# A change to a kernel

A Trainium2 kernel in raw Bass. Each change is traced through the code before it is run; then its result is given, and at the end why.

## The inputs

From the reference program:

~~~python
kernel_name = 'mk_adj_resnorm_d1_adj_r2_04494c'
_drawn_inputs = setup_inputs
def setup_inputs(seed: int=0):
    np.random.seed(seed)
    _w = jnp.asarray
    def _rec_inputs():
        import jax
        import jax.numpy as jnp
        _gk = jax.random.key(seed)
        x = -0.001003 + 1 * jax.random.normal(jax.random.fold_in(_gk, 1), (4096, 128), jnp.float32)
        _a = jax.random.bernoulli(jax.random.fold_in(_gk, 2), 0.00390625, (4096, 4096))
        adj = _a.astype(jnp.int32)
        return (x, adj)
    x, adj = _rec_inputs()
    def _L0_gnn_setup():
        import jax, jax.numpy as jnp
        import numpy as np
        IN_FEATURES = 128
        OUT_FEATURES = 128
        N_HEADS = 4
        N_HIDDEN = OUT_FEATURES // N_HEADS
        N_NODES = 3072
        SLOPE = 0.01
        MASK_VAL = -9000000000000000.0
        key = jax.random.key(seed)
        k1, k2, k3, k4 = jax.random.split(key, 4)
        h = jax.random.normal(k1, (N_NODES, IN_FEATURES), dtype=jnp.float32)
        adj_mat = jax.random.randint(k2, (N_NODES, N_NODES), 0, 2, dtype=jnp.int32)
        W = jax.random.normal(k3, (IN_FEATURES, N_HIDDEN * N_HEADS), dtype=jnp.float32) * (1.414 * np.sqrt(2.0 / (IN_FEATURES + N_HIDDEN * N_HEADS)))
        a = jax.random.normal(k4, (N_HEADS, 2 * N_HIDDEN, 1), dtype=jnp.float32) * (1.414 * np.sqrt(2.0 / (2 * N_HIDDEN + 1)))
        return {'h': h, 'adj_mat': adj_mat, 'W': W, 'a': a}
    _L0_gnn_all = _L0_gnn_setup()
    _L0_gnn_in = {k: v for k, v in _L0_gnn_all.items() if k in ('W', 'a')}
    del _L0_gnn_all
    return {'x': x, 'adj': adj, 'L0_gnn_W': _L0_gnn_in['W'], 'L0_gnn_a': _L0_gnn_in['a']}
def setup_inputs(seed=0):
    import zlib
    import numpy as np
    out = dict(_drawn_inputs(seed))
    spreads = {}
    factors = {}
    for name, (base, spread) in spreads.items():
        noise = np.random.default_rng([zlib.crc32(name.encode()), seed]).standard_normal(out[name].shape)
        drawn = base * np.exp(spread * noise) if base else spread * noise
        out[name] = jnp.asarray(drawn.astype(out[name].dtype))
    for name, factor in factors.items():
        out[name] = (out[name] * factor).astype(out[name].dtype)
    return out
~~~

## The kernel

This version passes the check below. Lines that stand in the diff are not repeated here, as marked.

~~~python
import concourse.bass as bass
from concourse import mybir
from contextlib import ExitStack
def graph_attention_residual_norm(
    nc: bass.Bass,
    x: bass.AP,
    adj: bass.AP,
    W: bass.AP,
    a: bass.AP,
    score_rows: bass.AP,
    out: bass.AP,
):
    fp32 = mybir.dt.float32
    bf16 = mybir.dt.bfloat16
    fp8 = mybir.dt.float8e4
    i32 = mybir.dt.int32
    u32 = mybir.dt.uint32
    u8 = mybir.dt.uint8
    ALU = mybir.AluOpType
    ACT = mybir.ActivationFunctionType
    AX = mybir.AxisListType
    N, F = x.shape
    H = a.shape[0]
    D = F // H
    K = D + 1
# ... lines 26 to 41 stand in the diff
    BANK = 512
    NB_ACC = NT // PER
    READS = NB_ACC // 2
    DVE_TILES = (1,)
    BY_MATMUL = (0, 1)
    ACT_STORES = tuple(range(0, STEPS, 2))
    CONVERT_SPAN = GROUPS - 8
    DVE_STORE_LAG, ACT_STORE_LAG = 4, 6
    JOIN_AT = 2
    FINISH_AT = (4, 6)
    X_AT = 10
    S4_AFTER = 8
    CONVERT_FIRST = 5
    BIG = float(2 ** 60)
    TINY = float(2.0 ** -100)
# ... lines 57 to 63 stand in the diff
    LATE_STORES = {0: (12, 13), 1: (14,), 2: (15,)}
    def dve_tiles(g):
        return DVE_TILES[g % len(DVE_TILES)]
    def j_by_matmul(g):
        return bool(BY_MATMUL[g % len(BY_MATMUL)])
    def act_stores(k):
        return k < STEPS or k % STEPS in ACT_STORES
    def stores_before(k, by_act):
        return sum(act_stores(i) == by_act for i in range(k))
    act_before = [0]
    dve_before = [0]
# ... lines 75 to 81 stand in the diff
        return ((s % H) * NB_ACC + j) % ACC
    def reads_before(s, j):
        had = [(s0, j0) for s0 in range(s) for j0 in range(NB_ACC) if bank_of(s0, j0) == bank_of(s, j)]
        return had[-1][0] * READS + had[-1][1] // 2 + 1 if had else None
    ctx = ExitStack()
    with ctx:
        def sb(name, shape, dt):
            return ctx.enter_context(nc.sbuf_tensor(name, shape, dt))
        def pb(name, shape, dt):
            return ctx.enter_context(nc.psum_tensor(name, shape, dt))
        def sem(name):
# ... lines 93 to 101 stand in the diff
        heads = sb("heads", [P, NT, H, K], fp32)
        joined = sb("joined", [P, NT, 2, K], fp32)
        y = sb("y", [P, NT, F], fp32)
        rden = sb("rden", [P, NT, H], fp32)
        stats = sb("stats", [P, NT, 6], fp32)
        moments = sb("moments", [P, NT, 2], fp32)
# ... lines 108 to 113 stand in the diff
        avec = sb("avec", [P, H, 2, D], fp32)
        wprod = sb("wprod", [P, H, 2, D], fp32)
        wa = sb("wa", [P, 2, H], fp32)
        wx = sb("wx", [P, H, K], fp32)
        xsum = sb("xsum", [P, XSUMS], fp32)
        sT = sb("sT", [P, N // P, H], fp32)
        t = sb("t", [P, T, H], fp32)
        tneg = sb("tneg", [P, T, H], fp32)
        tbig = sb("tbig", [P, T, H], fp32)
        eA = sb("eA", [P, T, H], fp32)
        eB = sb("eB", [P, T, H], fp32)
        ab = sb("ab", [P, N // P, H, 2], fp32)
        tmax = sb("tmax", [P, H], fp32)
        tcol = sb("tcol", [H, 1], fp32)
# ... lines 128 to 154 stand in the diff
        srow_in = [sem(f"srow_in{i}") for i in range(2)]
        s4_out, y_out = sem("s4_out"), sem("y_out")
        ident_ready, consts_ready = sem("ident_ready"), sem("consts_ready")
        pool_chain = sem("pool_chain")
        dve_chain = sem("dve_chain")
        wx_ready = sem("wx_ready")
        start_filled = sem("start_filled")
        start_read_act = sem("start_read_act")
        start_read_dve = sem("start_read_dve")
# ... lines 164 to 171 stand in the diff
        act_above, dve_above = sem("act_above"), sem("dve_above")
        i_ready, j_ready = sem("i_ready"), sem("j_ready")
        group_summed = sem("group_summed")
# ... lines 175 to 180 stand in the diff
            else:
                eng.wait_ge(start_read_act, u + 1 - sum(v < u for v in VECTOR_READS))
        def was_stored(eng, k):
            eng.wait_ge(stored_act if act_stores(k) else stored_dve, stores_before(k + 1, act_stores(k)))
        block = ctx.enter_context(nc.Block())
        x_tiles = x.rearrange("(b q r) f -> q b (r f)", q=P, r=R)
        x_rows = x.rearrange("(c j p) f -> c p j f", p=P, j=NT)
        out_rows = out.rearrange("(c j p) f -> c p j f", p=P, j=NT)
        @block.sync
        def _(sp):
            sp.dma_start(xq.rearrange("p b r f -> p b (r f)"), x_tiles).then_inc(x_in, 16)
            sp.dma_start(wraw[:, :], W).then_inc(w_in, 16)
            sp.dma_start(avec[:, :, :, :].rearrange("p h k d -> p (h k d)"),
                         a.rearrange("h e o -> (h e o)").partition_broadcast(P)).then_inc(a_in, 16)
            def load_adj(k):
                if k >= 2:
                    sp.wait_ge(rows_converted, k - 1)
                n, half = k // 2, k % 2
                sp.dma_start(adj_rows[:, k % 2, :],
                             adj[n * P:(n + 1) * P, half * HALF:(half + 1) * HALF]).then_inc(adj_in[k % 2], 16)
# ... lines 201 to 208 stand in the diff
                load_adj(k)
            start_was_read(sp, U_ST - 1)
            sp.dma_start(score_rows, s4).then_inc(s4_out, 16)
            load_adj(S4_AFTER)
            sp.wait_ge(s4_out, 16)
            load_srow(0)
            load_srow(1)
            sp.dma_start(y[:, :, :], x_rows[0]).then_inc(y_in, 16)
# ... lines 217 to 224 stand in the diff
                    if CONVERT_AT[i] == gc and k < NCH * STEPS:
                        load_adj(k)
                if gc == X_AT and c:
                    sp.wait_ge(y_normed, c)
                    sp.dma_start(out_rows[c - 1], y[:, :, :]).then_inc(y_out, 16)
                    sp.wait_ge(y_out, 16 * c)
                    sp.dma_start(y[:, :, :], x_rows[c]).then_inc(y_in, 16)
            sp.wait_ge(y_normed, NCH)
            sp.dma_start(out_rows[NCH - 1], y[:, :, :]).then_inc(y_out, 16)
            sp.wait_ge(y_out, 16 * NCH)
        @block.gpsimd
        def _(pool):
            made = [0]
            def link(ins):
                made[0] += 1
                ins.then_inc(pool_chain, 1)
                pool.wait_ge(pool_chain, made[0])
# ... lines 242 to 267 stand in the diff
                pool.tensor_tensor(rstd[:, :], rstd[:, :], power[:, :], ALU.pow).then_inc(rstd_ready, 1)
        @block.scalar
# ... lines 270 to 287 stand in the diff
                    store_edges(p // 4)
                    store_edges(p // 4 + 1)
# ... lines 290 to 318 stand in the diff
                    if STORE_AT[i] == gc and act_stores(STEPS + i):
                        store_edges((c + 1) * STEPS + i)
        @block.vector
        def _(dve):
            made = [0]
            def link(ins):
                made[0] += 1
                ins.then_inc(dve_chain, 1)
                dve.wait_ge(dve_chain, made[0])
            def convert(k):
                dve.wait_ge(adj_in[k % 2], 16 * (k // 2 + 1))
                if k >= 2:
                    dve.wait_ge(words_turned, k - 1)
                nc.vector.tensor_scalar(edge_rows[:, k % 2, :], adj_rows[:, k % 2, :], 0.0, EDGE,
# ... lines 333 to 346 stand in the diff
            w3 = wraw[:, :].rearrange("p (h d) -> p h d", h=H)
            link(nc.vector.tensor_tensor(wprod[:, :, :, :], w3.unsqueeze(2).broadcast_to([P, H, 2, D]),
                                         avec[:, :, :, :], ALU.mult))
            link(nc.vector.tensor_reduce(wa[:, :, :].rearrange("p k h -> p h k"), wprod[:, :, :, :], AX.X, ALU.add))
            nc.vector.tensor_copy(wx[:, :, 0:D], w3)
            nc.vector.tensor_copy(wx[:, :, D:K], wa[:, 1, :].unsqueeze(2)).then_inc(wx_ready, 1)
            for k in range(CONVERT_FIRST):
                convert(k)
            start_was_read(dve, U_MEAN - 1)
            link(nc.vector.tensor_copy(t[:, :, :], h1[:, :, :, D]))
            nc.vector.tensor_reduce(tmax[:, :], t[:, :, :].rearrange("p t h -> p h t"), AX.X,
                                    ALU.max).then_inc(tmax_ready, 1)
            nc.vector.memset(h1[:, :, :, D], 1.0)
            dve.wait_ge(consts_ready, 1)
            dve.wait_ge(start_filled, U_MEAN + 1)
# ... lines 362 to 369 stand in the diff
                                    ALU.mult).then_inc(tdiag_ready, 1)
# ... lines 371 to 376 stand in the diff
            dve.wait_ge(start_read_dve, len(VECTOR_READS))
            for to in (eA, eB):
                last = nc.vector.tensor_tensor(to[:, :, :], t[:, :, :],
                                               tall[:, :].unsqueeze(1).broadcast_to([P, T, H]), ALU.subtract)
            last.then_inc(exp_in, 1)
            start_was_read(dve, U_ST)
            link(nc.vector.tensor_tensor(sT[:, :, :], sT[:, :, :],
                                         tall[:, :].unsqueeze(1).broadcast_to([P, N // P, H]), ALU.add))
            nc.vector.tensor_scalar(ab[:, :, :, 0], sT[:, :, :], 0.99, 0.0, ALU.mult, ALU.min)
# ... lines 386 to 418 stand in the diff
                    dve.wait_ge(stored_act, stores_before(STEPS * (c + 1), True))
                    if c and stores_before(STEPS * (c + 1), False):
                        dve.wait_ge(stored_dve, stores_before(STEPS * (c + 1), False))
                if g == 0:
                    dve.wait_ge(a_split, H)
                    dve.wait_ge(b_split, H)
                if g >= ISLOTS:
                    dve.wait_ge(group_summed, g - ISLOTS + 1)
                nc.vector.scalar_tensor_tensor(imat[:, g % ISLOTS, :].bitcast(u32),
                                               above[:, g % CSLOTS, :].bitcast(u32), I_SHIFT,
# ... lines 429 to 435 stand in the diff
                    dve.wait_ge(group_summed, j_groups[n - JSLOTS] + 1)
                nc.vector.tensor_tensor(jmat[:, n % JSLOTS, :].bitcast(u32), imat[:, g % ISLOTS, :].bitcast(u32),
# ... lines 438 to 444 stand in the diff
                    nc.vector.tensor_reduce(joined[:, i * NT // READS:(i + 1) * NT // READS, :, :], view, AX.X,
                                            ALU.add).then_inc(sums_read, 1)
                dve.wait_ge(sums_read, (s + 1) * READS)
                if s == 0:
                    dve.wait_ge(exp_done, 3)
                rows = ab[:, c * NT:(c + 1) * NT, h, :]
                link(nc.vector.tensor_tensor(joined[:, :, :, :], joined[:, :, :, :],
                                             rows.unsqueeze(3).broadcast_to([P, NT, 2, K]), ALU.mult))
                link(nc.vector.tensor_tensor(heads[:, :, h, :], joined[:, :, 0, :], joined[:, :, 1, :], ALU.add))
            def finish(c, part):
                if part == 0:
                    link(nc.vector.reciprocal(rden[:, :, :], heads[:, :, :, D]))
                    link(nc.vector.tensor_tensor(heads[:, :, :, 0:D], heads[:, :, :, 0:D],
                                                 rden[:, :, :].unsqueeze(3).broadcast_to([P, NT, H, D]), ALU.mult))
                    dve.wait_ge(y_in, 16 * (c + 1))
                    y4 = y[:, :, :].rearrange("p j (h d) -> p j h d", h=H)
                    link(nc.vector.tensor_tensor(y4, y4, heads[:, :, :, 0:D], ALU.add))
                    for j in range(NT):
                        last = nc.vector.bn_stats(stats[:, j, :], y[:, j, :])
                    link(last)
                    for j in range(NT):
                        last = nc.vector.bn_aggr(moments[:, j, :], stats[:, j, :])
                    last.then_inc(moments_ready, 1)
                else:
                    dve.wait_ge(rstd_ready, c + 1)
                    for j in range(NT):
                        last = nc.vector.tensor_scalar(y[:, j, :], y[:, j, :], moments[:, j, 0:1], rstd[:, j:j + 1],
                                                       ALU.subtract, ALU.mult)
# ... lines 473 to 479 stand in the diff
                for i in range(STEPS if c + 1 < NCH else 0):
                    if STORE_AT[i] == gc and not act_stores(STEPS + i):
                        store_edges((c + 1) * STEPS + i)
                    if CONVERT_AT[i] == gc:
                        convert((c + 1) * STEPS + i)
                if b == JOIN_AT and s:
                    join(s - 1)
                if not j_by_matmul(g):
                    make_j(g)
                if c and gc in FINISH_AT:
                    finish(c - 1, FINISH_AT.index(gc))
            join(NCH * H - 1)
            finish(NCH - 1, 0)
            finish(NCH - 1, 1)
        @block.tensor
        def _(pe):
            def turn_words(k):
                pe.wait_ge(rows_converted, k + 1)
                if k >= 2:
# ... lines 499 to 506 stand in the diff
                    start_was_read(pe, u - ACC)
# ... lines 508 to 528 stand in the diff
            nc.tensor.matmul(free_bank(U_MEAN)[0:XSUMS, 0:H * K], xsum[:, :],
                             wx[:, :, :].rearrange("p h k -> p (h k)"), start=True, stop=True).then_inc(start_filled, 1)
# ... lines 531 to 558 stand in the diff
                if not j_by_matmul(g):
                    pe.wait_ge(j_ready, j_before[g + 1])
                for j in range(NT):
                    bank = bank_of(s, j // PER)
                    if b == 0 and j % PER == 0:
                        had = reads_before(s, j // PER)
                        if had:
                            pe.wait_ge(sums_read, had)
                        nc.tensor.matmul(acc[:, bank, :, :], ones[:, :],
# ... lines 568 to 576 stand in the diff
                                             skip_group_check=True)
                            j_m = edges[:, c % 2, b, cols].bitcast(fp8)
                        else:
                            nc.tensor.matmul(to[:, 0:KP], i_m, weights[:, k, h, 0:KP], start=False, stop=False,
# ... lines 581 to 587 stand in the diff
    import concourse.bacc as bacc
    from concourse.bass_utils import run_bass_kernel_spmd
    nc = bacc.Bacc("TRN2", target_bir_lowering=False, num_devices=1)
    arrays = {"x": x, "adj": adj, "W": L0_gnn_W, "a": L0_gnn_a}
    arrays = {name: np.ascontiguousarray(value) for name, value in arrays.items()}
    args = [nc.dram_tensor(name, v.shape, mybir.dt.from_np(v.dtype), kind="ExternalInput").ap()
            for name, v in arrays.items()]
    heads = arrays["a"].shape[0]
    rows, features = arrays["x"].shape
    score_rows = nc.dram_tensor("score_rows", (heads, rows), mybir.dt.float32, kind="Internal").ap()
    out = nc.dram_tensor("out", (rows, features), mybir.dt.float32, kind="ExternalOutput").ap()
    graph_attention_residual_norm(nc, *args, score_rows, out)
    r = run_bass_kernel_spmd(nc, [arrays], core_ids=[0])
    return r.results[0]["out"]
~~~

## The check

Each version is built for the chip and then run in the instruction-level simulator with its race detector on. The run must end, and the outputs must be finite and agree with the reference within bounds. A version can fail by a data race, a semaphore race, a deadlock, NaN or inf, wrong values, a read of memory that it has not written, or a refusal by the build. The simulator fills memory that was never written with NaN and refuses most reads of bytes that still belong to an earlier tile.

## Change 1, to the kernel above

~~~diff
--- before.py
+++ after.py
@@ -26,16 +26,19 @@
     PARTS = 3
     KP = PARTS * K
     P = 128
-    R = 4
+    R = 2
     B = N // (P * R)
     T = B * R
+    GT = 4
+    GB = GT // R
+    G = T // GT
     CH = 1024
     NCH = N // CH
     NT = CH // P
     HB = B // 2
     HALF = N // 2
     STEPS = 2 * NT
-    GROUPS = H * B
+    GROUPS = H * G
     ALLG = NCH * GROUPS
     ACC = 6
     PER = 2
@@ -57,7 +60,7 @@
     EPS = 1e-5
     CSLOTS, ISLOTS, JSLOTS = 4, 3, 3
     EDGE, I_SHIFT = -0.125, 5
-    XSUMS = B
+    XSUMS = N // BANK
     CONVERT_AT = [i * CONVERT_SPAN // (STEPS - 1) for i in range(STEPS)]
     TURN_AT = [at + 1 for at in CONVERT_AT]
     STORE_AT = [at + (ACT_STORE_LAG if i in ACT_STORES else DVE_STORE_LAG) for i, at in enumerate(CONVERT_AT)]
@@ -75,7 +78,7 @@
     j_groups = [g for g in range(ALLG) if not j_by_matmul(g)]
     j_before = [0]
     for g in range(ALLG):
-        act_before.append(act_before[-1] + R - dve_tiles(g))
+        act_before.append(act_before[-1] + GT - dve_tiles(g))
         dve_before.append(dve_before[-1] + dve_tiles(g))
         j_before.append(j_before[-1] + (not j_by_matmul(g)))
     def bank_of(s, j):
@@ -93,9 +96,9 @@
             return ctx.enter_context(nc.semaphore(name))
         adj_rows = sb("adj_rows", [P, 2, HALF], i32)
         edge_rows = sb("edge_rows", [P, 2, HALF], fp8)
-        edges = sb("edges", [P, 2, B, CH * R], u8)
-        above = sb("above", [P, CSLOTS, CH * R], u8)
-        ij = sb("ij", [P, ISLOTS + JSLOTS, CH * R], u8)
+        edges = sb("edges", [P, 2, G, GB * CH * R], u8)
+        above = sb("above", [P, CSLOTS, GB * CH * R], u8)
+        ij = sb("ij", [P, ISLOTS + JSLOTS, GB * CH * R], u8)
         imat, jmat = ij[:, 0:ISLOTS, :], ij[:, ISLOTS:, :]
         weights = sb("weights", [P, T + 1, H, 2 * KP], bf16)
         srow = sb("srow", [P, 2, CH], fp32)
@@ -108,6 +111,7 @@
         rstd = sb("rstd", [P, NT], fp32)
         power = sb("power", [P, NT], fp32)
         ident = sb("ident", [P, P], fp32)
+        ident16 = sb("ident16", [P, P], bf16)
         ones = sb("ones", [P, P], bf16)
         onesf = sb("onesf", [H, P], fp32)
         wraw = sb("wraw", [P, F], fp32)
@@ -128,27 +132,40 @@
         tdiag = sb("tdiag", [H, H], fp32)
         tall = sb("tall", [P, H], fp32)
         meanw = sb("meanw", [P, H, K], fp32)
-        split_a = sb("split_a", [P, T + 1, K], fp32)
+        split = sb("split", [P, T * K], fp32)
         ij32 = ij[:, :, :].rearrange("p s c -> p (s c)").bitcast(fp32)
         h1 = ij32[:, 0:T * H * K].rearrange("p (t h k) -> p t h k", t=T, h=H)
-        split_b = ij32[:, T * H * K:T * H * K + (T + 1) * K].rearrange("p (t k) -> p t k", k=K)
-        early = edges[:, 1, :, :].rearrange("p b c -> p (b c)").bitcast(fp32)
+        late_above = above[:, CSLOTS - 3:, :].rearrange("p s c -> p (s c)").bitcast(fp32)[:, 0:2 * T * K].rearrange(
+            "p (z c) -> p z c", z=2)
+        def split_a(h):
+            return late_above[:, h % 2, :].rearrange("p (t k) -> p t k", k=K)
+        def split_b(h):
+            at = (split[:, :], ij32[:, T * H * K:T * H * K + T * K])[h % 2]
+            return at.rearrange("p (t k) -> p t k", k=K)
+        def part_of(h, side, part):
+            return weights[:, 0:T, h, side * KP + part * K:side * KP + (part + 1) * K]
+        early = edges[:, 1, :, :].rearrange("p g c -> p (g c)").bitcast(fp32)
         xq = early[:, 0:T * F].rearrange("p (b r f) -> p b r f", b=B, r=R)
         xT = early[:, T * F:2 * T * F]
         s4 = early[0:H, 0:N]
         acc_all = pb("acc_all", [P, ACC, PER, BANK // PER], fp32)
         acc = acc_all[:, :, :, 0:2 * KP]
-        tr = [pb(f"tr{i}", [P, BANK], fp32) for i in range(2)]
+        tr = [pb(f"tr{i}", [P, 2 * BANK], bf16) for i in range(2)]
+        def columns(i, j):
+            first = (i // R) * CH * R + i % R
+            if j is None:
+                return slice(first, first + CH * R - R + 1, R)
+            return slice(first + j * P * R, first + (j + 1) * P * R - R + 1, R)
         def start_bank(u):
             return acc_all[:, u % ACC, :, :].rearrange("p j c -> p (j c)")
         U_XT = 0
-        U_PROJ = U_XT + B
+        U_PROJ = U_XT + N // BANK
         U_MEAN = U_PROJ + T // 2
         U_TMAX = U_MEAN + 1
-        U_S4 = U_TMAX + 1
+        U_TALL = U_TMAX + 1
+        U_S4 = U_TALL + 1
         U_ST = U_S4 + N // BANK
-        U_TALL = U_ST + 1
-        U_ALL = U_TALL + 1
+        U_ALL = U_ST + 1
         VECTOR_READS = (U_MEAN, U_TMAX, U_TALL)
         x_in, w_in, a_in, y_in = sem("x_in"), sem("w_in"), sem("a_in"), sem("y_in")
         adj_in = [sem(f"adj_in{i}") for i in range(2)]
@@ -164,8 +181,13 @@
         tmax_ready, tdiag_ready = sem("tmax_ready"), sem("tdiag_ready")
         t_ready = sem("t_ready")
         exp_in, exp_done = sem("exp_in"), sem("exp_done")
-        mean_ready = sem("mean_ready")
+        a_residual1, a_residual2 = sem("a_residual1"), sem("a_residual2")
+        b_product = sem("b_product")
+        b_residual1, b_residual2 = sem("b_residual1"), sem("b_residual2")
+        b_high = sem("b_high")
+        a_middle, b_middle = sem("a_middle"), sem("b_middle")
         a_split, b_split = sem("a_split"), sem("b_split")
+        mean_split = sem("mean_split")
         rows_converted = sem("rows_converted")
         words_turned = sem("words_turned")
         stored_act, stored_dve = sem("stored_act"), sem("stored_dve")
@@ -175,6 +197,10 @@
         sums_read = sem("sums_read")
         rden_ready, added = sem("rden_ready"), sem("added")
         moments_ready, rstd_ready, y_normed = sem("moments_ready"), sem("rstd_ready"), sem("y_normed")
+        def store_place(k):
+            c, n, half = k // STEPS, k // 2 % NT, k % 2
+            blocks = edges[:, c % 2, :, :].rearrange("p g (b x) -> p (g b) x", b=GB)
+            return blocks[:, half * HB:(half + 1) * HB, n * P * R:(n + 1) * P * R]
         def start_was_read(eng, u):
             if u in VECTOR_READS:
                 eng.wait_ge(start_read_dve, sum(v <= u for v in VECTOR_READS))
@@ -201,8 +227,8 @@
             def load_srow(s):
                 c, h = s // H, s % H
                 if s >= 2:
-                    sp.wait_ge(act_above, act_before[(s - 1) * B])
-                    sp.wait_ge(dve_above, dve_before[(s - 1) * B])
+                    sp.wait_ge(act_above, act_before[(s - 1) * G])
+                    sp.wait_ge(dve_above, dve_before[(s - 1) * G])
                 sp.dma_start(srow[:, s % 2, :],
                              score_rows[h, c * CH:(c + 1) * CH].partition_broadcast(P)).then_inc(srow_in[s % 2], 16)
             for k in range(S4_AFTER):
@@ -217,8 +243,8 @@
             for k in range(S4_AFTER + 1, STEPS + 2):
                 load_adj(k)
             for g in range(ALLG):
-                c, gc, s = g // GROUPS, g % GROUPS, g // B
-                if g % B == 0 and s >= 1 and s + 1 < NCH * H:
+                c, gc, s = g // GROUPS, g % GROUPS, g // G
+                if g % G == 0 and s >= 1 and s + 1 < NCH * H:
                     load_srow(s + 1)
                 for i in range(STEPS):
                     k = (c + 1) * STEPS + i + 2
@@ -242,26 +268,25 @@
             link(pool.memset(ident[:, :], 0.0))
             pool.affine_select(out=ident[:, :], in_=ident[:, :], compare_op=ALU.not_equal, fill=1.0,
                                base=0, pattern=[[-1, P]], channel_multiplier=1).then_inc(ident_ready, 1)
+            pool.wait_ge(ident_ready, 1)
+            link(pool.tensor_copy(ident16[:, :], ident[:, :]))
             link(pool.memset(ones[:, :], 1.0))
             link(pool.memset(power[:, :], -0.5))
             link(pool.memset(meanw[:, :, :], 0.0))
             pool.memset(onesf[:, :], 1.0).then_inc(consts_ready, 1)
             pool.wait_ge(exp_done, 2)
             link(pool.tensor_scalar(eB[:, :, :], eB[:, :, :], -1.0, 0.0, ALU.mult, ALU.add))
-            for h in range(H):
-                w = weights[:, :, h, KP:2 * KP].rearrange("p t (c k) -> p t c k", k=K)
-                if h:
-                    pool.wait_ge(b_split, h)
-                link(pool.tensor_tensor(split_b[:, 0:T, :], h1[:, :, h, :],
-                                        eB[:, :, h:h + 1].broadcast_to([P, T, K]), ALU.mult))
-                if h == 0:
-                    pool.wait_ge(mean_ready, 1)
-                link(pool.tensor_copy(split_b[:, T, :], meanw[:, h, :]))
-                link(pool.tensor_copy(w[:, :, 0, :], split_b))
-                link(pool.tensor_tensor(split_b, split_b, w[:, :, 0, :], ALU.subtract))
-                link(pool.tensor_copy(w[:, :, 1, :], split_b))
-                link(pool.tensor_tensor(split_b, split_b, w[:, :, 1, :], ALU.subtract))
-                pool.tensor_copy(w[:, :, 2, :], split_b).then_inc(b_split, 1)
+            for pair in range(0, H, 2):
+                for h in (pair, pair + 1):
+                    if h >= 2:
+                        pool.wait_ge(b_split, h - 1)
+                    pool.tensor_tensor(split_b(h), h1[:, :, h, :],
+                                       eB[:, :, h:h + 1].broadcast_to([P, T, K]), ALU.mult).then_inc(b_product, 1)
+                for part in range(2):
+                    for h in (pair, pair + 1):
+                        pool.wait_ge((b_high, b_middle)[part], h + 1)
+                        pool.tensor_tensor(split_b(h), split_b(h), part_of(h, 1, part),
+                                           ALU.subtract).then_inc((b_residual1, b_residual2)[part], 1)
             for c in range(NCH):
                 pool.wait_ge(moments_ready, c + 1)
                 link(pool.tensor_scalar(rstd[:, :], moments[:, :, 1], 1.0, EPS, ALU.mult, ALU.add))
@@ -270,18 +295,18 @@
         def _(act):
             def store_edges(k):
                 act.wait_ge(words_turned, k + 1)
-                c, n, half = k // STEPS, k // 2 % NT, k % 2
+                c = k // STEPS
                 if k == STEPS + min(ACT_STORES, default=0):
                     act.wait_ge(start_filled, U_ALL)
                     act.wait_ge(s4_out, 16)
                 if c >= 2:
                     act.wait_ge(group_summed, (c - 1) * GROUPS)
-                to = edges[:, c % 2, half * HB:(half + 1) * HB, n * P * R:(n + 1) * P * R].bitcast(fp32)
-                act.copy(to, tr[k % 2][:, :].rearrange("p (b n) -> p b n", b=HB)).then_inc(stored_act, 1)
-            for k in range(B):
+                act.copy(store_place(k).bitcast(fp32), tr[k % 2][:, :].bitcast(fp32).rearrange("p (b n) -> p b n", b=HB)
+                         ).then_inc(stored_act, 1)
+            for k in range(N // BANK):
                 act.wait_ge(start_filled, U_XT + k + 1)
-                nc.scalar.activation(xT[:, k * BANK:(k + 1) * BANK].rearrange("f (q r) -> f r q", r=R),
-                                     start_bank(U_XT + k).rearrange("f (r q) -> f r q", r=R), ACT.Identity,
+                nc.scalar.activation(xT[:, k * BANK:(k + 1) * BANK].rearrange("f (b q r) -> f b r q", b=GB, r=R),
+                                     start_bank(U_XT + k).rearrange("f (b r q) -> f b r q", b=GB, r=R), ACT.Identity,
                                      accum_out=xsum[:, k:k + 1]).then_inc(start_read_act, 1)
             for p in range(T // 2):
                 if p % 8 == 0:
@@ -290,29 +315,46 @@
                 act.wait_ge(start_filled, U_PROJ + p + 1)
                 act.copy(h1[:, 2 * p:2 * p + 2, :, :].rearrange("p t h k -> p (t h k)"),
                          start_bank(U_PROJ + p)[:, 0:2 * H * K]).then_inc(start_read_act, 1)
+            act.wait_ge(exp_in, 1)
+            nc.scalar.activation(eA[:, :, :], eA[:, :, :], ACT.Exp).then_inc(exp_done, 1)
+            nc.scalar.activation(eB[:, :, :], eB[:, :, :], ACT.Exp, scale=0.01).then_inc(exp_done, 1)
             for k in range(N // BANK):
                 act.wait_ge(start_filled, U_S4 + k + 1)
                 act.copy(s4[:, k * BANK:(k + 1) * BANK], start_bank(U_S4 + k)[0:H, :]).then_inc(start_read_act, 1)
+                if k % 4 == 3:
+                    store_edges(4 + k // 2 - 1)
+                    store_edges(4 + k // 2)
             act.wait_ge(start_filled, U_ST + 1)
             act.copy(sT[:, :, :].rearrange("p i h -> p (i h)"),
                      start_bank(U_ST)[:, 0:(N // P) * H]).then_inc(start_read_act, 1)
-            act.wait_ge(exp_in, 1)
-            nc.scalar.activation(eA[:, :, :], eA[:, :, :], ACT.Exp).then_inc(exp_done, 1)
-            nc.scalar.activation(eB[:, :, :], eB[:, :, :], ACT.Exp, scale=0.01).then_inc(exp_done, 1)
-            act.wait_ge(exp_in, 2)
-            nc.scalar.activation(ab[:, :, :, :], ab[:, :, :, :], ACT.Exp).then_inc(exp_done, 1)
-            for k in range(4, min(LATE_STORES[0])):
+            early_stores = list(range(8, min(LATE_STORES[0])))
+            for pair in range(0, H, 2):
+                for part in range(PARTS):
+                    for h in (pair, pair + 1):
+                        if part:
+                            act.wait_ge((a_residual1, a_residual2)[part - 1], h + 1)
+                            act.copy(part_of(h, 0, part), split_a(h)).then_inc((a_middle, a_split)[part - 1], 1)
+                        act.wait_ge((b_product, b_residual1, b_residual2)[part], h + 1)
+                        act.copy(part_of(h, 1, part), split_b(h)).then_inc((b_high, b_middle, b_split)[part], 1)
+                    if early_stores and part == 1:
+                        store_edges(early_stores.pop(0))
+                if pair == 0:
+                    act.wait_ge(exp_in, 2)
+                    nc.scalar.activation(ab[:, :, :, :], ab[:, :, :, :], ACT.Exp).then_inc(exp_done, 1)
+            for k in early_stores:
                 store_edges(k)
             act.wait_ge(t_ready, 1)
             for g in range(ALLG):
-                c, gc, h, b, s = g // GROUPS, g % GROUPS, g // B % H, g % B, g // B
+                c, gc, h, b, s = g // GROUPS, g % GROUPS, g // G % H, g % G, g // G
                 if b == 0:
                     act.wait_ge(srow_in[s % 2], 16 * (s // 2 + 1))
+                if g == 1:
+                    act.wait_ge(a_split, H)
                 if g >= CSLOTS:
                     act.wait_ge(i_ready, g - CSLOTS + 1)
-                for r in range(R - dve_tiles(g)):
-                    nc.scalar.activation(above[:, g % CSLOTS, r:CH * R:R], srow[:, s % 2, :], ACT.Sigmoid,
-                                         bias=tbig[:, b * R + r, h:h + 1], scale=BIG).then_inc(act_above, 1)
+                for i in range(GT - dve_tiles(g)):
+                    nc.scalar.activation(above[:, g % CSLOTS, columns(i, None)], srow[:, s % 2, :], ACT.Sigmoid,
+                                         bias=tbig[:, b * GT + i, h:h + 1], scale=BIG).then_inc(act_above, 1)
                 for k in LATE_STORES.get(g, ()):
                     store_edges(k)
                 for i in range(STEPS if c + 1 < NCH else 0):
@@ -333,14 +375,13 @@
                                         ALU.is_gt, ALU.mult, saturate=False).then_inc(rows_converted, 1)
             def store_edges(k):
                 dve.wait_ge(words_turned, k + 1)
-                c, n, half = k // STEPS, k // 2 % NT, k % 2
+                c = k // STEPS
                 if c == 1:
                     dve.wait_ge(start_filled, U_ALL)
                     dve.wait_ge(s4_out, 16)
                 if c >= 2:
                     dve.wait_ge(group_summed, (c - 1) * GROUPS)
-                to = edges[:, c % 2, half * HB:(half + 1) * HB, n * P * R:(n + 1) * P * R].bitcast(u32)
-                nc.vector.tensor_copy(to, tr[k % 2][:, :].bitcast(u32).rearrange("p (b n) -> p b n", b=HB)
+                nc.vector.tensor_copy(store_place(k).bitcast(u32), tr[k % 2][:, :].bitcast(u32).rearrange("p (b n) -> p b n", b=HB)
                                       ).then_inc(stored_dve, 1)
             dve.wait_ge(w_in, 16)
             dve.wait_ge(a_in, 16)
@@ -362,8 +403,7 @@
             link(nc.vector.tensor_scalar(meanw[0:XSUMS, :, :].rearrange("p h k -> p (h k)"),
                                          start_bank(U_MEAN)[0:XSUMS, 0:H * K], TINY, None,
                                          ALU.mult))
-            nc.vector.memset(meanw[0:XSUMS, :, D], TINY * (N // XSUMS)).then_inc(mean_ready, 1)
-            dve.wait_ge(mean_ready, 1)
+            link(nc.vector.memset(meanw[0:XSUMS, :, D], TINY * (N // XSUMS)))
             dve.wait_ge(start_filled, U_TMAX + 1)
             link(nc.vector.tensor_reduce(tcol[:, :], start_bank(U_TMAX)[0:H, 0:P], AX.X, ALU.max))
             nc.vector.tensor_scalar(tdiag[:, :], ident[0:H, 0:H], tcol[:, :], None,
@@ -371,6 +411,12 @@
             dve.sem_inc(start_read_dve, 2)
             nc.vector.tensor_scalar(tneg[:, :, :], t[:, :, :], -1.0, None, ALU.mult)
             nc.vector.tensor_scalar(tbig[:, :, :], t[:, :, :], BIG, None, ALU.mult).then_inc(t_ready, 1)
+            both = weights[:, T, :, :].rearrange("p h (z c k) -> p h z c k", z=2, k=K)
+            for part in range(PARTS):
+                link(nc.vector.tensor_copy(both[:, :, :, part, :], meanw[:, :, :].unsqueeze(2).broadcast_to([P, H, 2, K])))
+                if part < PARTS - 1:
+                    link(nc.vector.tensor_tensor(meanw[:, :, :], meanw[:, :, :], both[:, :, 0, part, :], ALU.subtract))
+            nc.vector.sem_inc(mean_split, 1)
             convert(CONVERT_FIRST)
             dve.wait_ge(start_filled, U_TALL + 1)
             nc.vector.tensor_copy(tall[:, :], start_bank(U_TALL)[:, 0:H]).then_inc(start_read_dve, 1)
@@ -386,33 +432,41 @@
             nc.vector.tensor_scalar(ab[:, :, :, 1], sT[:, :, :], -0.99, 0.0, ALU.mult,
                                     ALU.min).then_inc(exp_in, 1)
             def compare(g):
-                h, b, s = g // B % H, g % B, g // B
+                h, b, s = g // G % H, g % G, g // G
                 n = dve_tiles(g)
                 if n and b < 2:
                     dve.wait_ge(srow_in[s % 2], 16 * (s // 2 + 1))
+                if n and g == 1:
+                    dve.wait_ge(a_split, H)
                 if n and g >= CSLOTS:
                     dve.wait_ge(i_ready, g - CSLOTS + 1)
-                for r in range(R - n, R):
-                    nc.vector.tensor_scalar(above[:, g % CSLOTS, r:CH * R:R], srow[:, s % 2, :],
-                                            tneg[:, b * R + r, h:h + 1], None, ALU.is_ge).then_inc(dve_above, 1)
+                for i in range(GT - n, GT):
+                    nc.vector.tensor_scalar(above[:, g % CSLOTS, columns(i, None)], srow[:, s % 2, :],
+                                            tneg[:, b * GT + i, h:h + 1], None, ALU.is_ge).then_inc(dve_above, 1)
             dve.wait_ge(exp_done, 1)
-            for h in range(H):
-                w = weights[:, :, h, 0:KP].rearrange("p t (c k) -> p t c k", k=K)
-                if h:
-                    dve.wait_ge(a_split, h)
-                nc.vector.tensor_tensor(split_a[:, 0:T, :], h1[:, :, h, :],
-                                        eA[:, :, h:h + 1].broadcast_to([P, T, K]), ALU.mult)
-                link(nc.vector.tensor_copy(split_a[:, T, :], meanw[:, h, :]))
-                link(nc.vector.tensor_copy(w[:, :, 0, :], split_a[:, :, :]))
-                link(nc.vector.tensor_tensor(split_a[:, :, :], split_a[:, :, :], w[:, :, 0, :], ALU.subtract))
-                link(nc.vector.tensor_copy(w[:, :, 1, :], split_a[:, :, :]))
-                link(nc.vector.tensor_tensor(split_a[:, :, :], split_a[:, :, :], w[:, :, 1, :], ALU.subtract))
-                nc.vector.tensor_copy(w[:, :, 2, :], split_a[:, :, :]).then_inc(a_split, 1)
-                left = STEPS - CONVERT_FIRST - 1
-                for k in range(left * h // H, left * (h + 1) // H):
-                    convert(CONVERT_FIRST + 1 + k)
+            todo = list(range(CONVERT_FIRST + 1, STEPS))
+            for pair in range(0, H, 2):
+                for h in (pair, pair + 1):
+                    if h >= 2:
+                        dve.wait_ge(a_split, h - 1)
+                    link(nc.vector.tensor_tensor(split_a(h), h1[:, :, h, :],
+                                                 eA[:, :, h:h + 1].broadcast_to([P, T, K]), ALU.mult))
+                    link(nc.vector.tensor_copy(part_of(h, 0, 0), split_a(h)))
+                    nc.vector.tensor_tensor(split_a(h), split_a(h), part_of(h, 0, 0),
+                                            ALU.subtract).then_inc(a_residual1, 1)
+                convert(todo.pop(0))
+                convert(todo.pop(0))
+                for h in (pair, pair + 1):
+                    dve.wait_ge(a_middle, h + 1)
+                    nc.vector.tensor_tensor(split_a(h), split_a(h), part_of(h, 0, 1),
+                                            ALU.subtract).then_inc(a_residual2, 1)
+                convert(todo.pop(0))
+                if pair == 0:
+                    convert(todo.pop(0))
+            for k in todo:
+                convert(k)
             def make_i(g):
-                c, b = g // GROUPS, g % B
+                c, b = g // GROUPS, g % G
                 dve.wait_ge(act_above, act_before[g + 1])
                 dve.wait_ge(dve_above, dve_before[g + 1])
                 if g % GROUPS == 0:
@@ -429,7 +483,7 @@
                                                edges[:, c % 2, b, :].bitcast(u32), ALU.logical_shift_left,
                                                ALU.bitwise_and).then_inc(i_ready, 1)
             def make_j(g):
-                c, b = g // GROUPS, g % B
+                c, b = g // GROUPS, g % G
                 n = j_before[g]
                 dve.wait_ge(i_ready, g + 1)
                 if n >= JSLOTS:
@@ -438,7 +492,7 @@
                                         edges[:, c % 2, b, :].bitcast(u32), ALU.bitwise_xor).then_inc(j_ready, 1)
             def join(s):
                 c, h = s // H, s % H
-                dve.wait_ge(group_summed, (s + 1) * B)
+                dve.wait_ge(group_summed, (s + 1) * G)
                 for i in range(READS):
                     first = bank_of(s, 2 * i)
                     view = acc[:, first:first + 2, :, :].rearrange("p b j (z c k) -> p (b j) z k c", z=2, k=K)
@@ -473,7 +527,7 @@
                     last.then_inc(y_normed, 1)
             compare(0)
             for g in range(ALLG):
-                c, gc, b, s = g // GROUPS, g % GROUPS, g % B, g // B
+                c, gc, b, s = g // GROUPS, g % GROUPS, g % G, g // G
                 if g + 1 < ALLG:
                     compare(g + 1)
                 make_i(g)
@@ -499,8 +553,8 @@
                     was_stored(pe, k - 2)
                 for b in range(HB):
                     last = nc.tensor.transpose(tr[k % 2][:, b * P:(b + 1) * P],
-                                               edge_rows[:, k % 2, b * P * R:(b + 1) * P * R].bitcast(fp32),
-                                               ident[:, :])
+                                               edge_rows[:, k % 2, b * P * R:(b + 1) * P * R].bitcast(bf16),
+                                               ident16[:, :])
                 last.then_inc(words_turned, 1)
             def free_bank(u):
                 if u >= ACC:
@@ -508,21 +562,22 @@
                 return start_bank(u)
             pe.wait_ge(ident_ready, 1)
             pe.wait_ge(x_in, 16)
-            for k in range(B):
+            for k in range(N // BANK):
                 to = free_bank(U_XT + k)
-                for r in range(R):
-                    last = nc.tensor.transpose(to[:, r * P:(r + 1) * P], xq[:, k, r, :], ident[:, :])
+                for i in range(GT):
+                    last = nc.tensor.transpose(to[:, i * P:(i + 1) * P], xq[:, k * GB + i // R, i % R, :], ident[:, :])
                 last.then_inc(start_filled, 1)
             pe.wait_ge(wx_ready, 1)
+            pe.wait_ge(consts_ready, 1)
             for p in range(T // 2):
                 if p % 8 == 0:
                     turn_words(p // 4)
                     turn_words(p // 4 + 1)
                 to = free_bank(U_PROJ + p)
-                start_was_read(pe, U_XT + min(p // 2, B - 1))
+                start_was_read(pe, U_XT + p // 2)
                 for z in range(2):
                     k = 2 * p + z
-                    nodes = xT[:, (k // R) * BANK + k % R:(k // R + 1) * BANK:R]
+                    nodes = xT[:, (k // R) * P * R + k % R:(k // R + 1) * P * R:R]
                     last = nc.tensor.matmul(to[:, z * H * K:(z + 1) * H * K], nodes,
                                             wx[:, :, :].rearrange("p h k -> p (h k)"), start=True, stop=True)
                 last.then_inc(start_filled, 1)
@@ -531,28 +586,32 @@
             to = free_bank(U_TMAX)
             pe.wait_ge(tmax_ready, 1)
             nc.tensor.transpose(to[0:H, 0:P], tmax[:, :], ident[:, :]).then_inc(start_filled, 1)
+            to = free_bank(U_TALL)
+            pe.wait_ge(tdiag_ready, 1)
+            nc.tensor.matmul(to[:, 0:H], onesf[:, :], tdiag[:, :], start=True, stop=True).then_inc(start_filled, 1)
             for k in range(N // BANK):
                 nc.tensor.matmul(free_bank(U_S4 + k)[0:H, :], wa[:, 0, :], xT[:, k * BANK:(k + 1) * BANK],
                                  start=True, stop=True).then_inc(start_filled, 1)
+                if k % 4 == 3:
+                    turn_words(4 + k // 2 - 1)
+                    turn_words(4 + k // 2)
             to = free_bank(U_ST)
             for i in range(N // P):
                 last = nc.tensor.matmul(to[:, i * H:(i + 1) * H], xT[:, i * P:(i + 1) * P], wa[:, 0, :],
                                         start=True, stop=True)
             last.then_inc(start_filled, 1)
-            to = free_bank(U_TALL)
-            pe.wait_ge(tdiag_ready, 1)
-            pe.wait_ge(consts_ready, 1)
-            nc.tensor.matmul(to[:, 0:H], onesf[:, :], tdiag[:, :], start=True, stop=True).then_inc(start_filled, 1)
-            for k in range(4, STEPS):
+            for k in range(8, STEPS):
                 turn_words(k)
             for u in range(U_ALL - ACC, U_ALL):
                 start_was_read(pe, u)
             for g in range(ALLG):
-                c, gc, h, b, s = g // GROUPS, g % GROUPS, g // B % H, g % B, g // B
+                c, gc, h, b, s = g // GROUPS, g % GROUPS, g // G % H, g % G, g // G
                 for i in range(STEPS if c + 1 < NCH else 0):
                     if TURN_AT[i] == gc:
                         turn_words((c + 1) * STEPS + i)
                 if b == 0 and c == 0:
+                    if h == 0:
+                        pe.wait_ge(mean_split, 1)
                     pe.wait_ge(a_split, h + 1)
                     pe.wait_ge(b_split, h + 1)
                 pe.wait_ge(i_ready, g + 1)
@@ -568,9 +627,9 @@
                                          weights[:, T, h, :].unsqueeze(1).broadcast_to([P, PER, 2 * KP]),
                                          start=True, stop=False, skip_group_check=True)
                     to = acc[:, bank, j % PER, :]
-                    for r in range(R):
-                        k = b * R + r
-                        cols = slice(j * P * R + r, (j + 1) * P * R, R)
+                    for i in range(GT):
+                        k = b * GT + i
+                        cols = columns(i, j)
                         i_m = imat[:, g % ISLOTS, cols].bitcast(fp8)
                         if j_by_matmul(g):
                             nc.tensor.matmul(to, i_m, weights[:, k, h, :], start=False, stop=False,
@@ -581,7 +640,7 @@
                                              skip_group_check=True)
                             j_m = jmat[:, j_before[g] % JSLOTS, cols].bitcast(fp8)
                         last = nc.tensor.matmul(to[:, KP:2 * KP], j_m, weights[:, k, h, KP:2 * KP], start=False,
-                                                stop=(b == B - 1 and r == R - 1), skip_group_check=True)
+                                                stop=(b == G - 1 and i == GT - 1), skip_group_check=True)
                 last.then_inc(group_summed, 1)
 def kernel(x, adj, L0_gnn_W, L0_gnn_a):
     import numpy as np
~~~

### Trace

1. Hunks in order.
- Constants: `R = 2`, so B=16, T=32; new GT=4, GB=2, G=8. GROUPS = H*G = 32, ALLG=128, STEPS=16, HB=8. XSUMS = 4096//512 = 8.
- `act_before` now counts with GT.
- `edges`, `above`, `ij` reshaped; `ident16` added.
- `split_a` becomes a view of `above`, `split_b` a view of `split` or `ij32`; `tr` becomes bf16; `columns` added. U_TALL moves before U_S4.
- Semaphores for the shared splits; `mean_split` replaces `mean_ready`.
- `store_place`; SP `load_srow` uses G.
- Pool: builds `ident16`; its split keeps only products and subtractions.
- ACT: new xT view, both Exps moved ahead of the s4 copies, stores 4..7 moved into the s4 loop, cast copies of the splits, a wait on `a_split` at g==1.
- DVE: store places, `mean_split` block, paired split loop with converts inside, G in compare, make and join.
- PE: bf16 transposes, TALL before S4, `turn_words` 4..7 inside the S4 loop, `columns` in the main loop.

2. Does SBUF fit? In bytes per partition: adj_rows 16384, edge_rows 4096, edges 65536, above 16384, ij 24576, weights 33*4*198*2 = 52272, srow 8192: 187440. heads 4224, joined 2112, y 4096, rden 128, stats 192, moments 64, rstd 32, power 32: 198320. ident 512, ident16 256, ones 256, onesf 512, wraw 512, avec 1024, wprod 1024, wa 32, wx 528, xsum 32: 203008. sT 512, five of 512, ab 1024, tmax/tcol/tdiag/tall 52, meanw 528: 207684. split 4224 gives 211908. The SBUF page of the Trainium skill puts the usable space at about 208 KiB, 212992 bytes. About 1 KiB is left, and rounding each tensor to 32 bytes adds only about 124 bytes. PSUM: six banks for `acc_all`, and each `tr` is 1024*2 = 2 KiB, eight banks in all.

3. Is the word layout consistent? `edge_rows[..., b*256:(b+1)*256].bitcast(bf16)` is 128 columns, and eight outputs of 128 bf16 fill 1024 slots. Input, identity and output are all bf16. The bytes are 0x80 and 0xA0, so every pair has exponent bits of at least 1 and no subnormal word arises. `store_place` gives [P, 8, 256] u8, as fp32 [P, 8, 64]; the source is 512 fp32 split 8 by 64. `columns(3, 7)` runs from 3841 to 4096 by 2, which is 128 elements; `columns(3, None)` runs from 2049 to 4096, which is 1024. Tile k = 4b+i holds nodes (k//2)*256 + 2q + k%2, and the `nodes` slice of xT matches. This closes.

4. Do the borrowed buffers collide? `late_above` starts at slot 1 and takes 8448 bytes of 12288. `compare(0)` and ACT's g=0 write slot 0 only; g=1 on both engines waits for `a_split` H. The odd `split_b` ends at 16896+4224 = 21120 of 24576 bytes in `ij`, and `make_i(0)` waits for both split semaphores. Closed by those waits.

5. Start units: XT 0..7, PROJ 8..23, MEAN 24, TMAX 25, TALL 26, S4 27..34, ST 35, U_ALL 36. ACT reads 8+16+8+1 = 33 of them and DVE reads 3. `start_was_read(U_ST)` becomes `start_read_act >= 35+1-3 = 33`, which is met only after ACT's sT copy. For TALL, PE waits on `tdiag_ready`, which DVE makes from TMAX before `convert(5)`; that order is free of a cycle.

6. Early turns. DVE runs `convert(0)` to `convert(4)`. PE turns 0 and 1 at p=0, and 2 and 3 at p=8. `convert(4)` needs `words_turned >= 3`; `turn_words(2)` needs store 0, which ACT does at its p=0. After the mean block comes `convert(CONVERT_FIRST)`, that is `convert(5)`, needing `words_turned >= 4`, also met. `rows_converted` is then 6.

7. Are the turns inside the S4 loop served in time? PE runs `if k % 4 == 3: turn_words(4 + k // 2 - 1); turn_words(4 + k // 2)`. At k=3, 3//2 = 1 gives words 4 and 5, which need `rows_converted` 5 and 6. These are available after step 6. At k=7, 7//2 = 3 gives words 6 and 7, and `pe.wait_ge(rows_converted, k + 1)` asks for 7 and then 8.

8. Who supplies the seventh `rows_converted`? Only `convert` on DVE increments it. After `convert(5)` the DVE sequence is printed without a gap: wait for U_TALL+1, `tall` copy, `dve.wait_ge(start_read_dve, len(VECTOR_READS))`, the eA/eB subtractions with `exp_in`, then `start_was_read(dve, U_ST)`, sT and ab work, the definition of `compare`, `dve.wait_ge(exp_done, 1)`, and the list `todo = list(range(CONVERT_FIRST + 1, STEPS))`. The first `convert(todo.pop(0))`, `convert(6)`, stands after the first pair's splits, hence behind the U_ST wait.

9. Can the U_ST wait be met first? It needs `start_read_act >= 33`. The 33rd increment is ACT's sT copy, after `act.wait_ge(start_filled, U_ST + 1)`, value 36. PE fills U_ST in the `for i in range(N // P)` loop, which its program places after the whole S4 loop, so after `turn_words(6)` and `turn_words(7)`. The PE queue stands at the wait `rows_converted >= 7` with `start_filled` at 35. ACT has finished its eighth s4 copy (`start_read_act` 32) and stands in `store_edges(6)` at `words_turned >= 7`, with 6 reached.

10. Could another engine break the circle? SP's adj loads do not increment `rows_converted`; `load_adj(7)` needs only 6. After the loads of 0..7, SP waits for U_ST-1, value 32, which is met, and goes on. Pool waits for `exp_done` and the split semaphores. The removed order had turns 4 onward after ST and TALL, so PE did not need `convert(6)` before filling ST. Nothing printed moves `convert(6)` forward; CONVERT_FIRST stays 5. The cycle is PE (needs convert 6) → DVE (needs the sT copy) → ACT (needs words 6, then ST) → PE.

11. Remaining places, briefly. `part_of` writes T tiles and DVE writes tile T, guarded by `mean_split`. Pool's products wait for `b_split` h-1 before reusing a buffer, and DVE's wait for `a_split` h-1. ACT waits for each residual before casting. `(a_middle, a_split)` and `(b_high, b_middle, b_split)` counts rise in h order on one engine. No earlier fault appears there; most of these instructions come after the stall.

12. Weighing: space, layout and aliasing close. The circular wait of steps 7 to 9 lies on every schedule, since each wait precedes its partner's supply in that engine's own instruction order. The forecast is that the run stops in the start phase, with PE waiting for `rows_converted` 7, DVE for `start_read_act` 33 and ACT for `words_turned` 7, before any output is written.

Verdict before the run: it deadlocks (chance of passing: 3 in 100).

### Result

The version deadlocked.

~~~text
DeadlockException: Deadlock detected!
simulate(): machine quiescent with 38 timeline(s) still parked — deadlock:
  core 0 I-1100: parked on SemWait { wait: SyncWait { sync_type: semaphore, id: 116, ant_name: Some("start_read_act"), wait_mode: sem_ge_imm, wait_value: Some(33), wait_reg: None }, receive_overhead_ns: 7 }
  core 0 I-267: parked on SemWait { wait: SyncWait { sync_type: semaphore, id: 128, ant_name: Some("b_high"), wait_mode: sem_ge_imm, wait_value: Some(1), wait_reg: None }, receive_overhead_ns: 35 }
[cut]
~~~

## Trying a fix

Steps 7 to 9 already found it. The first parked wait, `start_read_act` at least 33, is DVE's `start_was_read(dve, U_ST)`, ahead of `convert(6)`. The `b_high` wait is Pool, held downstream by ACT. `convert(6)` and `convert(7)` must precede the U_ST wait, which keeps the early turns.

~~~diff
--- before.py
+++ after.py
@@ -426,4 +426,6 @@
                                                tall[:, :].unsqueeze(1).broadcast_to([P, T, H]), ALU.subtract)
             last.then_inc(exp_in, 1)
+            for k in range(CONVERT_FIRST + 1, S4_AFTER):
+                convert(k)
             start_was_read(dve, U_ST)
             link(nc.vector.tensor_tensor(sT[:, :, :], sT[:, :, :],
@@ -445,5 +447,5 @@
                                             tneg[:, b * GT + i, h:h + 1], None, ALU.is_ge).then_inc(dve_above, 1)
             dve.wait_ge(exp_done, 1)
-            todo = list(range(CONVERT_FIRST + 1, STEPS))
+            todo = list(range(S4_AFTER, STEPS))
             for pair in range(0, H, 2):
                 for h in (pair, pair + 1):
~~~

Converts 6 and 7 need `words_turned` 5 and 6, given by turns 4 and 5 at k=3, and loads 6 and 7, which SP issues before its U_ST-1 wait. ACT already has `exp_in` 1. The list now holds 8 to 15 and seven pops leave 15; each later convert still follows the residuals that ACT's stores wait for. No space is added. The remaining risk is a race or wrong value in the start phase that the stall hid. Chance of passing: 82 in 100.

The patched version passed the check.

The run confirms that the stall is gone, and the check found no second fault behind it; the patched version was not run on a chip. The patch cures the fault and keeps the early turns: `turn_words(6)` and `turn_words(7)` stay in the S4 loop. It gives up the converts 6 and 7 between the first pair's splits: DVE now finishes both before it starts the sT, ab and split work.

## Why change 1 failed

The rule comes from the code: each engine meets its waits in program order, so a supply must not stand behind a wait that can be met only after that same supply has been consumed. A wait on what the consumer did with earlier supplies, such as the `words_turned` wait in `convert`, is allowed. Before the change, PE turned words 4 onward only after filling ST, so DVE could wait for U_ST ahead of `convert(6)`. A chip would hang too; the Trainium skill's page on debugging hangs lists unsatisfiable semaphore waits as a cause.

The trace in hindsight. The forecast was right. Steps 7 to 9 decided it, and they hold. Step 10 leaves its SP account short: after the U_ST-1 wait at 32, SP can issue the `score_rows` store, but `load_adj(8)` then waits for `rows_converted` 7, so SP joins the stall without supplying what the circle needs. The patched version keeps the space, the byte layout and the borrowed buffers of steps 2 to 4, so those doubts are settled for the checker.

To carry over. When a change moves a consumer such as `turn_words` ahead of the fill that another engine waits for, list for each engine which waits now stand before the supplier (`convert(6)` here), and follow the semaphore counts around the circle.
